# A change to a kernel

A Trainium2 kernel in raw Bass. Each change is traced through the code before it is run; then its result is given, and at the end why.

## The inputs

The reference program's inputs, by name, type and shape:

~~~text
x: float32 [2, 128, 64, 64]
L0_conv_g1: float32 [128]
L0_conv_be1: float32 [128]
L0_conv_g2: float32 [128]
L0_conv_be2: float32 [128]
L0_conv_g3: float32 [128]
L0_conv_be3: float32 [128]
L0_conv_g4: float32 [128]
L0_conv_be4: float32 [128]
L0_conv_qkv_w: float32 [384, 128]
L0_conv_qkv_b: float32 [384]
L0_conv_rpb: float32 [4, 13, 13]
L0_conv_proj_w: float32 [128, 128]
L0_conv_proj_b: float32 [128]
L0_conv_w1: float32 [128, 128]
L0_conv_bl1: float32 [128]
L0_conv_w2: float32 [128, 128]
L0_conv_bl2: float32 [128]
L0_conv_w3: float32 [128, 128]
L0_conv_bl3: float32 [128]
L1_attn_W: float32 [384, 128]
L1_attn_b: float32 [384]
L1_ffn_router_w: float32 [128, 8]
L1_ffn_router_b: float32 [8]
L1_ffn_expert_w: float32 [8, 128, 128]
L1_ffn_expert_b: float32 [8, 128]
~~~

## The kernel

This version passes the check below. Parts that the changes do not touch are left out, as marked.

~~~python
from contextlib import ExitStack
import numpy as np
import concourse.bass as bass
from concourse import mybir
F32 = mybir.dt.float32
BF16 = mybir.dt.bfloat16
ALU = mybir.AluOpType
ACT = mybir.ActivationFunctionType
AX_X = mybir.AxisListType.X
B, C, H, W = 2, 128, 64, 64
TOK = H * W
HEADS, DH, K = 4, 32, 7
GROUPS = 32
NE = 8
P = 128
R = K // 2
QR, QC = 4, 8
KR, KC = QR + 2 * R, QC + 2 * R
NK = KR * KC
PW = W + 2 * R
PADT = 4
YH = H + 2 * PADT
KH = H + 2 * R
# ... lines 24 to 26 left out
STRIPS = W // QC
# ... lines 28 to 31 left out
BLK = 512
BROWS = BLK // W
NBLK = B * TOK // BLK
T = BLK // P
FAR = -1.0e30
VEC = ["g1", "be1", "g2", "be2", "g3", "be3", "g4", "be4", "bq", "bk", "bv", "bp", "bl1", "bl3", "lbq", "lbk"]
# ... lines 38 to 50 left out
def build(nc, x, kept, prep, rows, rpb, laT, expw, rw, rb, expb, out):
    ctx = ExitStack()
    with ctx:
# ... lines 54 to 56 left out
        def ps(stack, name, shape=(P, 512), dt=F32):
            return stack.enter_context(nc.psum_tensor(name, list(shape), dt))
# ... lines 59 to 66 left out
        WP, ident, groupavg, center, causal = (keep[:, len(VEC) + k * P:len(VEC) + (k + 1) * P] for k in range(5))
# ... lines 68 to 78 left out
        Y = sb(ctx, "Y", [P, B, YH, PW])
# ... lines 80 to 88 left out
        with ExitStack() as mem:
# ... lines 90 to 149 left out
            def _(sp):
# ... lines 151 to 162 left out
                for cc, c0 in enumerate((0, QC, W - QC)):
                    for qc in range(QC):
                        start = min(max(c0 + qc - R, 0), W - K)
                        at, idx = start - (c0 - R), start - (c0 + qc) + K - 1
# ... lines 167 to 169 left out
                for rc, r0 in enumerate((0, QR, H - QR)):
                    for qr in range(QR):
                        start = min(max(r0 + qr - R, 0), H - K)
                        at, idx = start - (r0 - R), start - (r0 + qr) + K - 1
# ... lines 174 to 180 left out
            def _(pool):
# ... lines 182 to 185 left out
                for b in range(B):
                    nc.gpsimd.memset(Y[:, b, 0:PADT, :], 0.0).then_inc(pads_set, 1)
                    nc.gpsimd.memset(Y[:, b, PADT + H:YH, :], 0.0).then_inc(pads_set, 1)
                    nc.gpsimd.memset(Y[:, b, PADT:PADT + H, 0:R], 0.0).then_inc(pads_set, 1)
                    nc.gpsimd.memset(Y[:, b, PADT:PADT + H, R + W:PW], 0.0).then_inc(pads_set, 1)
                    nc.gpsimd.memset(KEY[:, b, 0:R, :], 0.0).then_inc(pads_set, 1)
                    nc.gpsimd.memset(KEY[:, b, R + H:KH, :], 0.0).then_inc(pads_set, 1)
                    nc.gpsimd.memset(KEY[:, b, R:R + H, 0:R], 0.0).then_inc(pads_set, 1)
                    nc.gpsimd.memset(KEY[:, b, R:R + H, R + W:PW], 0.0).then_inc(pads_set, 1)
# ... lines 195 to 217 left out
            def _(act):
# ... lines 219 to 229 left out
                def normalise(i, par, d):
                    j, b = shift(i, par + d)
                    if exists(j):
                        m = B * j + b
                        wait(act, r_turned, m - 1)
                        nc.scalar.activation(rslot[:, b, :], X[:, b, bass.ds(j * BLK, BLK)], ACT.Identity,
# ... lines 236 to 246 left out
                def store_y(i, par):
                    j, b = shift(i, par - 3)
                    if exists(j):
                        m = B * j + b
                        wait(act, y_turned, m + 1)
                        nc.scalar.activation(Y[:, b, bass.ds(j * BROWS + PADT, BROWS), R:R + W],
                                             TB[b][:].rearrange("p (r c) -> p r c", c=W), ACT.Copy).then_inc(y_stored, 1)
                def store_k(i, par):
                    j, b = shift(i, par - 4)
                    if exists(j):
                        m = B * j + b
                        wait(act, k_made, m + 1)
                        nc.scalar.activation(KEY[:, b, bass.ds(j * BROWS + R, BROWS), R:R + W],
                                             KP[b][:].rearrange("p (r c) -> p r c", c=W), ACT.Identity,
# ... lines 261 to 274 left out
            def _(dve):
# ... lines 276 to 336 left out
                def stats(i, par):
                    j, b = shift(i, par)
                    if exists(j):
                        m = B * j + b
                        wait(dve, r_turned, m + 1)
                        wait(dve, y_mv, T * (m - 1))
                        for t in range(T):
                            nc.vector.bn_stats(tstat[:, b, t, :], TA[par][:, t * P:(t + 1) * P]).then_inc(y_stats, 1)
                        wait(dve, y_ready, T // 2 * (m - 1))
                        wait(dve, y_nb, m - 1)
                        wait(dve, y_stats, T * (m + 1))
                        settle(dve, passed["dve"])
                        for t in range(T):
                            nc.vector.bn_aggr(tmv[:, b, t, :], tstat[:, b, t, :]).then_inc(y_mv, 1)
                        wait(dve, y_mv, T * m + T)
                        wait(dve, y_rstd, m - 1)
                        nc.vector.tensor_scalar_add(tve[:, b, :], tmv[:, b, :, 1], 1e-5).then_inc(y_ve, 1)
# ... lines 354 to 366 left out
                def steps(i):
                    for par in range(4):
                        apply(i, par)
                        stats(i, par)
# ... lines 371 to 374 left out
            def _(pe):
                mm = nc.tensor.matmul
# ... lines 377 to 379 left out
                mm(wq_be, wqkv_in[:, 0, :], v("be1"), start=True, stop=True)
                mm(wk_be, wqkv_in[:, 1, :], v("be1"), start=True, stop=True)
                mm(wv_be, wqkv_in[:, 2, :], v("be1"), start=True, stop=True)
                mm(w1_be, w123_in[:, 0, :], v("be2"), start=True, stop=True)
                mm(w3_be, w123_in[:, 2, :], v("be4"), start=True, stop=True).then_inc(prep_cols, 1)
                pe.wait_ge(w_scaled, 2)
                mm(w1c_ps, center, w1g[:], start=True, stop=True)
                mm(w3c_ps, center, w3g[:], start=True, stop=True).then_inc(prep_mat, 1)
                pe.wait_ge(cols_done, 5)
                mm(wp_bv, WP, bvc[:], start=True, stop=True).then_inc(prep_bv, 1)
                pe.wait_ge(w1c_done, 2)
                mm(wpz_ps, wp_in, w1c[:], start=True, stop=True).then_inc(prep_mat, 1)
                pe.wait_ge(bpc_done, 1)
                rp = row_ps.rearrange("p (k c) -> p k c", k=3)
                mm(rp[:, 0, :], bvc[:], WP, start=True, stop=True)
                mm(rp[:, 1, :], bpc[:], w1c[:], start=True, stop=True)
                mm(rp[:, 2, :], v("be3"), w123_in[:, 1, :], start=True, stop=True).then_inc(prep_rows, 1)
                pe.wait_ge(gn_mom, 2)
                pe.wait_ge(rows_done, 3)
                mm(gsum, groupavg, mom[:].rearrange("p b s -> p (b s)"), start=True, stop=True).then_inc(gn_avg, 1)
# ... lines 400 to 402 left out
                def turn_r(i, par):
                    j, b = shift(i, par)
                    if exists(j):
# ... lines 406 to 409 left out
                        for t in range(T):
                            ins = nc.tensor.transpose(TA[par][:, t * P:(t + 1) * P], rslot[:, b, t * P:(t + 1) * P], ident)
                        ins.then_inc(r_turned, 1)
                def turn_y(i, par):
                    j, b = shift(i, par - 2)
                    if exists(j):
# ... lines 416 to 419 left out
                        for t in range(T):
                            ins = nc.tensor.transpose(TB[b][:, t * P:(t + 1) * P], yn[:, b, t * P:(t + 1) * P], ident)
                        ins.then_inc(y_turned, 1)
                def keys(i, par):
                    j, b = shift(i, par - 4)
                    if exists(j):
# ... lines 426 to 428 left out
                        mm(KP[b][:], WK[:], Y[:, b, bass.ds(j * BROWS + PADT, BROWS), R:R + W],
# ... lines 430 to 436 left out
        with ExitStack() as mem:
# ... lines 438 to 440 left out
            S = sb(mem, "S", [P, 2, 2, NK])
# ... lines 442 to 475 left out
            def _(pool):
                nc.gpsimd.memset(FR[:], 0.0).then_inc(frames_zero, 1)
                def table(i, par, d, rc):
                    s, b, m = strip_at(i, par, d)
                    if exists(s):
# ... lines 481 to 483 left out
                        nc.gpsimd.tensor_copy(tcur[:, b, rc:rc + 1, :], tab[:, bass.ds(cls, 1), rc, :]).then_inc(table_ready, 1)
# ... lines 485 to 504 left out
            def _(dve):
                def strip(i, par, d):
                    s, b, m = strip_at(i, par, d)
                    if exists(s):
                        wait(dve, qv_made, 4 * (m - 1))
                        nc.vector.tensor_copy(ystrip[:, b], Y[:, b, :, bass.ds(s * QC, KC)]).then_inc(strip_ready, 1)
# ... lines 511 to 555 left out
            def _(act):
# ... lines 557 to 581 left out
                def store_attn(i, par, d):
                    s, b, m = strip_at(i, par, d)
                    if exists(s):
                        wait(act, pv_done, PAIRS * (m + 1))
                        wait(act, strip_ready, m + 3 if not isinstance(m, int) else min(m + 3, NSTRIP))
                        nc.scalar.activation(Y[:, b, PADT:PADT + H, bass.ds(s * QC + R, QC)],
# ... lines 588 to 604 left out
            def _(pe):
                mm = nc.tensor.matmul
                def queries(i, par, d):
                    s, b, m = strip_at(i, par, d)
                    if exists(s):
                        wait(pe, strip_ready, m + 1)
                        wait(pe, v_ready, 3 * m)
                        mm(QV[0][:], WQ[:], ystrip[:, b, PADT:PADT + H, R:R + QC], start=True, stop=True).then_inc(qv_made, 1)
                def values(i, par, d, group):
                    s, b, m = strip_at(i, par, d)
                    if exists(s):
# ... lines 616 to 619 left out
                        for c in range(VG):
                            ch = VG * group + c
                            ins = mm(QV[VBANK[group]][0:CHK, c * P:(c + 1) * P],
# ... lines 623 to 625 left out
                def scores(i, par, p, d):
                    s, b, m, pp, g = pair_at(i, par, p, d)
                    if exists(s):
                        wait(pe, q_ready, HEADS * (m + 1))
                        wait(pe, scored, 2 * (g - 1))
                        for t in range(2):
                            tile = 2 * pp + t
                            ins = mm(SP[pp % 2][:, t * NK:(t + 1) * NK],
                                     Q[:, b, tile].rearrange("p h q -> p (h q)"),
                                     KEY[:, b, QR * tile:QR * tile + KR, bass.ds(s * QC, KC)], start=True, stop=True)
                        ins.then_inc(s_made, 1)
                def turn(i, par, p, d):
                    s, b, m, pp, g = pair_at(i, par, p, d)
                    if exists(s):
                        wait(pe, normed, g + 1)
                        wait(pe, pt_ready, g - 1)
                        for c in range(2):
                            for t in range(2):
                                at = (2 * c + t) * P
                                ins = nc.tensor.transpose(PP[pp % 2][0:CHK, at:at + P],
                                                          FR[:, pp % 2, (2 * t + c) * CHK:(2 * t + c + 1) * CHK], ident)
                        ins.then_inc(p_turned, 1)
                def weigh(i, par, p, d):
                    s, b, m, pp, g = pair_at(i, par, p, d)
                    if exists(s):
# ... lines 651 to 654 left out
                        for h in range(HEADS):
                            hs = slice(h * DH, (h + 1) * DH)
                            for c in range(2):
                                ins = mm(OP[b][hs, 2 * NQ * pp:2 * NQ * (pp + 1)], V[:, b, pp + c, hs],
                                         PT[:, pp % 2, c, :, hs], start=c == 0, stop=c == 1, tile_position=(0, h * DH))
                        ins.then_inc(pv_done, 1)
                def steps(i):
                    for par in range(2):
                        for p in range(PAIRS):
                            turn(i, par, p, 0)
# ... lines 665 to 678 left out
        with ExitStack() as mem:
            per = {}
            def counter(name, n=1):
                s = sem(name)
                per[name] = (s, n)
                return s
            def done(eng, name, m, n=None):
                s, each = per[name]
                m = min(m, NBLK - 1) if isinstance(m, int) else m
                wait(eng, s, each * m + (each if n is None else n))
            LW = sb(mem, "LW", [P, 3, P])
            EW = sb(mem, "EW", [P, NE * P])
            RW = sb(mem, "RW", [P, NE])
            RB = sb(mem, "RB", [P, NE])
            EBX = sb(mem, "EBX", [T * NE, T, P])
            rank = sb(mem, "rank", [P, T, NE])
# ... lines 695 to 699 left out
            aslot = two("aslot")
            rslot2, xslot, rT, xn, xnT, u, uT, x1b = (
                one(n) for n in ("rslot2", "xslot", "rT", "xn", "xnT", "u", "uT", "x1b"))
            x1, t0, t1 = two("x1"), two("t0"), two("t1")
            tn, tnT, eq, ek, rq, rk, qf, kf, kt, am = (
                one(n) for n in ("tn", "tnT", "eq", "ek", "rq", "rk", "qf", "kf", "kt", "am"))
# ... lines 706 to 708 left out
            td, osum = one("td"), one("osum")
# ... lines 710 to 713 left out
            gate = two("gate", (T, NE))
            gateT = sb(mem, "gateT", [T * NE, B, P])
            lg, is1, w1_, first, lg2, is2, w2_, second, ga, gb = (
                two(n, (T, NE)) for n in ("lg", "is1", "wt1", "first", "lg2", "is2", "wt2", "second", "ga", "gb"))
            top1, best1, top2, best2, gap, e2, dn, g1, g2 = (
                two(n, (T,)) for n in ("top1", "best1", "top2", "best2", "gap", "e2", "dn", "gt1", "gt2"))
            NORMS = {2: "p", 3: "x1", 4: "u", 5: "t0", 6: "t1"}
# ... lines 721 to 728 left out
            M = [ps(mem, f"M{i}") for i in range(2)]
# ... lines 730 to 733 left out
            for name, n in dict(a_copied=1, r_made=1, x_made=1, rt_made=1, rT_ready=1, z1_made=1, xt_made=1, x1_ready=T, x1b_ready=1,
                                xn_ready=T, xn_turned=1, xnT_ready=1, z2_made=1, u_ready=1, u_turned=1, uT_ready=1,
                                z3_made=1, t0_ready=T, p_made=1, tn_ready=T, tn_turned=1, tnT_ready=1, q_made=1,
                                k_made3=1, v_made=1, e_ready=4, v_stored=1, f_ready=2, k_turned=1, kt_ready=1,
                                a_made=1, a_masked=1, num_made=T, state_made=T, state_ready=T, den_ready=2, rden_ready=1,
                                t1_ready=T, td_ready=T, td_turned=1, tdT_ready=1, logits_made=1, gated=1, e2_ready=1,
                                gate_steps=18, g_turned=1, gT_ready=1, eb_made=1, moe_made=2 * T, prods=4 * T, sums=2 * T,
                                chain=4 * T, base_ready=1, osum_ready=1, o_turned=1, oT_ready=1).items():
                counter(name, n)
            for k in NORMS:
                counter(f"stats{k}", T)
# ... lines 745 to 749 left out
            inc = lambda ins, name: ins.then_inc(per[name][0], 1)
            tile = lambda t: slice(t * P, (t + 1) * P)
            NPAIR = NBLK // B
            LAG = dict(pre=0, a=1, b=2, e=3, c=4, g=5, d=6, h=7, o=8)
# ... lines 754 to 766 left out
            def _(sp):
# ... lines 768 to 770 left out
                sp.dma_start(RB[:], rb.broadcast_to([P, NE])).then_inc(lw_in, 16)
                sp.wait_ge(ebx_zero, 1)
                for t in range(T):
                    sp.dma_start(EBX[t * NE:(t + 1) * NE, t, :], expb).then_inc(ebx_in, 16)
                def steps(i):
                    for par in range(2):
                        if s := stream(i, par, "o"):
                            j, b, m = s
                            done(sp, "oT_ready", m)
                            sp.dma_start(out[b][:, bass.ds(j * BLK, BLK)], oT[:, b, :]).then_inc(stored[b], 16)
# ... lines 781 to 784 left out
            def _(pool):
                tt = nc.gpsimd.tensor_tensor
                nc.gpsimd.memset(EBX[:], 0.0).then_inc(ebx_zero, 1)
# ... lines 788 to 792 left out
                for e in range(NE):
                    nc.gpsimd.memset(rank[:, :, e:e + 1], float(NE - e)).then_inc(preset, 1)
# ... lines 795 to 810 left out
                def sums(s, t):
                    if s:
# ... lines 813 to 816 left out
                        done(pool, "osum_ready", m - 2)
                        inc(tt(psum4[:, b, tile(t)], half[:, t % 2, 0, :], half[:, t % 2, 1, :], ALU.add), "sums")
                def steps(i):
                    for par in range(2):
                        pre, a, b_, e, c, g, d, h, o = (stream(i, par, n) for n in LAG)
                        rstd(3, b_, "xn_ready")
# ... lines 823 to 828 left out
                        rstd(2, a, "x1_ready")
                        if b_:
                            j, b, m = b_
                            done(pool, "xt_made", m - 1)
                            inc(tt(xslot[:, b, :], X[:, b, bass.ds(j * BLK, BLK)], b3[:].broadcast_to([P, BLK]), ALU.add),
                                "x_made")
                        sums(h, 3)
                        if h:
                            j, b, m = h
                            done(pool, "chain", m)
                            done(pool, "sums", m)
                            done(pool, "o_turned", m - 1)
                            inc(tt(osum[:, b, :], acc[:, b, :], psum4[:, b, :], ALU.add), "osum_ready")
# ... lines 842 to 844 left out
            def _(act):
                copy = lambda dst, src: nc.scalar.activation(dst, src, ACT.Copy)
# ... lines 847 to 853 left out
                                                     bias=nb[k][:, b, t:t + 1], scale=rs[k][:, b, t:t + 1]), name)
                def evacuate(s, dst, src, made, name, reader, depth=1):
                    if s:
                        j, b, m = s
                        done(act, made, m)
                        done(act, reader, m - depth)
                        inc(copy(dst[:, b, :], src[:]), name)
                def experts(s, t):
                    if s:
                        j, b, m = s
                        done(act, "gated", m)
                        done(act, "moe_made", m, 2 * t + 1)
                        if t >= 2:
                            done(act, "sums", m, 2 * (t - 2) + 1)
                        else:
                            done(act, "sums", m - 1, 2 * (t + 2) + 1)
                        for e in range(4):
                            inc(nc.scalar.activation(prod[:, t % 2, e, :], M[0][:, tile(e)], ACT.Copy,
                                                     scale=gate[:, b, t, e:e + 1]), "prods")
                def features(s, n, bank, made, bias, e, r):
                    if s:
                        j, b, m = s
                        bias = vec[:, VI[bias]:VI[bias] + 1]
                        done(act, made, m)
                        done(act, "f_ready", m - 1)
                        inc(nc.scalar.activation(e[:, b, :], bank[:], ACT.Exp, bias=bias), "e_ready")
                        inc(nc.scalar.activation(r[:, b, :], bank[:], ACT.Relu, bias=bias), "e_ready")
                def running(s, tiles):
                    if s:
                        j, b, m = s
                        for t in tiles:
                            done(act, "state_made", m, t + 1)
                            done(act, "num_made", m, t)
                            inc(copy(state[:, b, (t + 1) % 2, :], SPS[:, b * (P + 1):(b + 1) * (P + 1)]), "state_ready")
                def steps(i):
                    for par in range(2):
# ... lines 890 to 906 stand in the diff
                            done(act, "u_turned", m - 1)
                            done(act, "stats4", m - 1)
                            inc(nc.scalar.activation(u[:, b, :], G[2][:], ACT.Relu), "u_ready")
                        running(g, (2, 3))
                        experts(h, 0)
                        evacuate(e, uT, G[2], "u_turned", "uT_ready", "z3_made")
                        evacuate(c, tnT, G[0], "tn_turned", "tnT_ready", "v_made")
                        apply(3, b_, xn, x1, "xn_ready", "xn_turned")
                        experts(h, 1)
                        features(c, 0, G[0], "q_made", "lbq", eq, rq)
                        evacuate(d, tdT, G[3], "td_turned", "tdT_ready", "moe_made", depth=2)
                        features(c, 1, G[1], "k_made3", "lbk", ek, rk)
                        apply(6, g, td, t1, "td_ready", "td_turned")
                        experts(h, 2)
                        if c:
                            j, b, m = c
# ... lines 923 to 930 stand in the diff
                            done(act, "gate_steps", m, 13)
                            done(act, "gated", m - 2)
                            inc(nc.scalar.activation(e2[:, b, :], gap[:, b, :], ACT.Exp), "e2_ready")
                act.wait_ge(preset, 5)
                over_blocks(act, steps)
            @block.vector
            def _(dve):
                tt, stt, ts = nc.vector.tensor_tensor, nc.vector.scalar_tensor_tensor, nc.vector.tensor_scalar
                def stats(k, s, src, made, between=lambda: None):
                    if s:
                        j, b, m = s
                        done(dve, made, m)
                        done(dve, f"mv{k}", m - 2)
                        for t in range(T):
                            inc(nc.vector.bn_stats(bn[k][:, b, t, :], src(b, t)), f"stats{k}")
                            between()
                        done(dve, f"nb{k}" if k in nb else f"rs{k}", m - 2)
                        done(dve, f"stats{k}", m)
                        settle(dve, passed["dve"])
                        for t in range(T):
                            inc(nc.vector.bn_aggr(mvs[k][:, b, t, :], bn[k][:, b, t, :]), f"mv{k}")
                def experts(s, t, between=lambda: None):
                    if s:
                        j, b, m = s
                        done(dve, "moe_made", m, 2 * t + 2)
                        done(dve, "gated", m)
                        done(dve, "base_ready", m)
                        done(dve, "osum_ready", m - 2)
                    for e in range(4):
                        if s:
                            if e:
                                done(dve, "chain", m, 4 * t + e)
                            inc(stt(acc[:, b, tile(t)], M[1][:, tile(e)], gate[:, b, t, 4 + e:5 + e],
                                    (acc if e else base)[:, b, tile(t)], ALU.mult, ALU.add), "chain")
                        between()
                def gating(s, n):
# ... lines 967 to 969 left out
                    wide = lambda v: v[:, b, :].unsqueeze(2).broadcast_to([P, T, NE])
# ... lines 971 to 980 left out
                    if n == 0:
                        done(dve, "logits_made", m)
                        done(dve, "gated", m - 2)
                        done(dve, "e2_ready", m - 2)
                        ins = tt(lg[:, b], G[3][:, 0:T * NE].rearrange("p (t e) -> p t e", t=T),
                                 RB[:].unsqueeze(1).broadcast_to([P, T, NE]), ALU.add)
                    else:
                        done(dve, "gate_steps", m, n)
                    if 1 <= n <= 5:
                        ins = pick(n - 1, lg, top1, is1, w1_, best1, first)
                    elif n == 6:
                        ins = stt(lg2[:, b], first[:, b], -3.0e38, lg[:, b], ALU.mult, ALU.add)
                    elif 7 <= n <= 11:
                        ins = pick(n - 7, lg2, top2, is2, w2_, best2, second)
                    elif n == 12:
                        ins = tt(gap[:, b, :], top2[:, b, :], top1[:, b, :], ALU.subtract)
                    elif n == 13:
                        done(dve, "e2_ready", m)
                        ins = nc.vector.tensor_scalar_add(dn[:, b, :], e2[:, b, :], 1.0)
                    elif n == 14:
                        ins = nc.vector.reciprocal(g1[:, b, :], dn[:, b, :])
                    elif n == 15:
                        ins = tt(g2[:, b, :], g1[:, b, :], e2[:, b, :], ALU.mult)
                    elif n == 16:
                        ins = tt(ga[:, b], first[:, b], wide(g1), ALU.mult)
                    elif n == 17:
                        ins = tt(gb[:, b], second[:, b], wide(g2), ALU.mult)
                    elif n == 18:
                        done(dve, "prods", m - 2)
                        done(dve, "g_turned", m - 2)
                        done(dve, "chain", m - 2)
                        inc(tt(gate[:, b], ga[:, b], gb[:, b], ALU.add), "gated")
                        return
                    inc(ins, "gate_steps")
                LATE = 13
                def features(s, n, e, r, f):
                    if s:
                        j, b, m = s
                        done(dve, "e_ready", m, 2 * n + 2)
                        done(dve, "a_made", m - 1)
                        done(dve, "num_made", m - 1)
                        inc(stt(f[:, b, :], e[:, b, :], 1.0, r[:, b, :], ALU.min, ALU.add), "f_ready")
# ... lines 1023 to 1030 stand in the diff
                            done(dve, "z1_made", m)
# ... lines 1032 to 1052 stand in the diff
                            done(dve, "rden_ready", m - 2)
                            for n, bank in enumerate((G[3], G[4])):
                                inc(nc.vector.tensor_scalar_add(
                                    den[:, b, 2 * n:2 * n + 2],
                                    bank[:, 0:2 * (P + 1)].rearrange("p (t n) -> p t n", t=2)[:, :, P], 1e-6), "den_ready")
                            done(dve, "den_ready", m)
                            done(dve, "t1_ready", m - 2)
                            inc(nc.vector.reciprocal(rden[:, b, :], den[:, b, :]), "rden_ready")
                            done(dve, "rden_ready", m)
                            done(dve, "base_ready", m - 2)
                            done(dve, "td_ready", m - 2)
                            for t in range(T):
                                bank, at = (G[3], G[4])[t // 2], (t % 2) * (P + 1)
                                inc(stt(t1[:, b, tile(t)], bank[:, at:at + P], rden[:, b, t:t + 1], t0[:, b, tile(t)],
                                        ALU.mult, ALU.add), "t1_ready")
                        experts(h, 0)
                        stats(6, g, lambda b, t: t1[:, b, tile(t)], "t1_ready")
                        if e:
                            j, b, m = e
                            done(dve, "xt_made", m)
                            done(dve, "t0_ready", m - 1)
                            inc(tt(x1b[:, b, :], x1[:, b, :], G[1][:], ALU.add), "x1b_ready")
                            done(dve, "z3_made", m)
                            done(dve, "rs4", m)
                            done(dve, "x1b_ready", m)
                            done(dve, "t1_ready", m - 2)
                            for t in range(T):
                                inc(stt(t0[:, b, tile(t)], G[2][:, tile(t)], rs[4][:, b, t:t + 1], x1b[:, b, tile(t)],
                                        ALU.mult, ALU.add), "t0_ready")
                        experts(h, 1)
                        stats(5, e, lambda b, t: t0[:, b, tile(t)], "t0_ready")
                        features(c, 0, eq, rq, qf)
                        features(c, 1, ek, rk, kf)
                        n = 0
                        def gate_step():
                            nonlocal n
                            if n < LATE:
                                gating(d, n)
                                n += 1
                        experts(h, 2, gate_step)
# ... lines 1093 to 1106 stand in the diff
                            done(dve, "num_made", m - 1)
# ... lines 1108 to 1113 stand in the diff
                dve.wait_ge(lw_in, 64)
                dve.wait_ge(preset, 5 + NE)
                over_blocks(dve, steps)
            @block.tensor
            def _(pe):
                mm, turn = nc.tensor.matmul, nc.tensor.transpose
                def bias(bank, name):
                    mm(bank[:].rearrange("p (t n) -> p t n", t=T), ones3[:],
                       bias3[:, BIAS.index(name)].unsqueeze(1).broadcast_to([96, T, P]), start=True, stop=False,
                       skip_group_check=True)
                def linear(bank, src, b, w, last=True):
                    for t in range(T):
                        ins = mm(bank[:, tile(t)], src[:, b, tile(t)], w, start=False, stop=True, skip_group_check=True)
                    return ins
                def turned(s, bank, src, ready, released, name):
                    if s:
                        j, b, m = s
                        done(pe, ready, m)
                        released(m)
                        for t in range(T):
                            ins = turn(bank[:, tile(t)], src[:, b, tile(t)], ident)
                        inc(ins, name)
                def experts(s, t):
                    if s:
                        j, b, m = s
                        done(pe, "tdT_ready", m)
                        done(pe, "prods", m, 4 * t)
                        inc(mm(M[0][:], tdT[:, b, tile(t)], EW[:, 0:BLK], start=True, stop=True), "moe_made")
                        done(pe, "chain", m, 4 * t)
                        done(pe, "base_ready", m)
                        inc(mm(M[1][:], tdT[:, b, tile(t)], EW[:, BLK:], start=True, stop=True), "moe_made")
                def num(s, tiles):
                    if s:
                        j, b, m = s
                        mine = slice(b * (P + 1), (b + 1) * (P + 1))
                        for t in tiles:
                            out = (G[3], G[4])[t // 2][:, (t % 2) * (P + 1):(t % 2 + 1) * (P + 1)]
                            mm(out, am[:, b, tile(t)], va[:, b, t, :], start=True, stop=False)
                            if t:
                                done(pe, "state_ready", m, t)
                            else:
                                done(pe, "state_ready", m - 1)
                            inc(mm(SPS[:, mine], kt[:, b, tile(t)], va[:, b, t, :], start=False, stop=True,
                                   skip_group_check=True), "state_made")
                            inc(mm(out, qf[:, b, tile(t)], state[:, b, t % 2, :], start=False, stop=True), "num_made")
                def steps(i):
                    for par in range(2):
# ... lines 1161 to 1178 stand in the diff
                            done(pe, "a_masked", m)
                            done(pe, "v_stored", m)
                            done(pe, "gate_steps", m - 2, 1)
# ... lines 1182 to 1195 stand in the diff
                        experts(h, 0)
                        turned(e, G[2], u, "u_ready", lambda m: None, "u_turned")
                        turned(c, G[0], tn, "tn_ready", lambda m: done(pe, "rT_ready", m + 2), "tn_turned")
                        turned(e, G[1], xslot, "x_made", lambda m: done(pe, "x1_ready", m + 1), "xt_made")
                        if e:
                            j, b, m = e
                            done(pe, "uT_ready", m)
                            for t in range(T):
                                ins = mm(G[2][:, tile(t)], uT[:, b, tile(t)], W3[:], start=True, stop=True)
                            inc(ins, "z3_made")
                        experts(h, 1)
                        if c:
                            j, b, m = c
                            done(pe, "tnT_ready", m)
                            inc(mm(G[0][:], LW[:, 0, :], tnT[:, b, :], start=True, stop=True), "q_made")
                        turned(d, G[3], td, "td_ready", lambda m: done(pe, "t1_ready", m + 1), "td_turned")
                        if c:
                            j, b, m = c
                            done(pe, "x1b_ready", m + 1)
                            inc(mm(G[1][:], LW[:, 1, :], tnT[:, b, :], start=True, stop=True), "k_made3")
                        experts(h, 2)
                        if d:
                            j, b, m = d
                            done(pe, "tdT_ready", m)
                            for t in range(T):
                                ins = mm(G[3][:, t * NE:(t + 1) * NE], tdT[:, b, tile(t)], RW[:], start=True, stop=True)
                            inc(ins, "logits_made")
                        if c:
                            j, b, m = c
                            done(pe, "t1_ready", m - 1)
                            bias(G[4], "v")
                            inc(linear(G[4], tnT, b, LW[:, 2, :]), "v_made")
                        if a:
                            j, b, m = a
                            done(pe, "a_copied", m)
# ... lines 1231 to 1243 stand in the diff
                mm(SPS[:, 0:B * (P + 1)], ones3[:], zero3[:], start=True, stop=True).then_inc(state_zero, 1)
                pe.wait_ge(state_zero, 1)
                over_blocks(pe, steps)
def constants():
    eye = np.eye(P, dtype=np.float32)
    group = np.kron(np.eye(GROUPS), np.full((C // GROUPS, C // GROUPS), GROUPS / C)).astype(np.float32)
    center = (np.eye(P) - np.full((P, P), 1.0 / P)).astype(np.float32)
    causal = np.triu(np.ones((P, P), np.float32))
    return np.concatenate([eye, group, center, causal], axis=1)
def kernel(**inputs):
    import concourse.bacc as bacc
    from concourse.bass_utils import run_bass_kernel_spmd as run
    g = {k: np.asarray(v) for k, v in inputs.items()}
    L0, L1 = "L0_conv_", "L1_"
    qkvb, lab = g[L0 + "qkv_b"], g[L1 + "attn_b"]
    col = {**{n: g[L0 + n] for n in ("g1", "be1", "g2", "be2", "g3", "be3", "g4", "be4", "bl1", "bl3")},
           "bq": qkvb[0:C], "bk": qkvb[C:2 * C], "bv": qkvb[2 * C:], "bp": g[L0 + "proj_b"],
           "lbq": lab[0:C], "lbk": lab[C:2 * C]}
    side = lambda ws: np.stack([w.T for w in ws], axis=1)
    arrays = {
        "x": g["x"].reshape(B, C, TOK),
        "kept": np.concatenate([np.stack([col[n] for n in VEC], axis=1), g[L0 + "proj_w"].T, constants()], axis=1),
        "prep": side(np.split(g[L0 + "qkv_w"], 3) + [g[L0 + "w1"], g[L0 + "w2"], g[L0 + "w3"], g[L0 + "proj_w"].T]),
        "rows": np.stack([g[L0 + "proj_b"], g[L0 + "bl2"], lab[2 * C:]])[None],
        "rpb": g[L0 + "rpb"],
        "laT": side(np.split(g[L1 + "attn_W"], 3)),
        "expw": g[L1 + "ffn_expert_w"].transpose(1, 0, 2).reshape(C, NE * C),
        "rw": g[L1 + "ffn_router_w"],
        "rb": g[L1 + "ffn_router_b"].reshape(1, NE),
        "expb": g[L1 + "ffn_expert_b"],
    }
    arrays = {k: np.ascontiguousarray(v) for k, v in arrays.items()}
    nc = bacc.Bacc("TRN2", target_bir_lowering=False, num_devices=1)
    args = {k: nc.dram_tensor("in_" + k, v.shape, mybir.dt.from_np(v.dtype), kind="ExternalInput").ap()
            for k, v in arrays.items()}
# ... lines 1279 to 1281 left out
    return r.results[0]["out"].reshape(B, C, H, W)
~~~

## The check

Each version is built for the chip and then run in the instruction-level simulator with its race detector on. The run must end, and the outputs must be finite and agree with the reference within bounds. A version can fail by a data race, a semaphore race, a deadlock, NaN or inf, wrong values, a read of memory that it has not written, or a refusal by the build. The simulator fills memory that was never written with NaN and refuses most reads of bytes that still belong to an earlier tile.

## Change 1, to the kernel above

~~~diff
--- before.py
+++ after.py
@@ -890,17 +890,17 @@
                         pre, a, b_, e, c, g, d, h, o = (stream(i, par, n) for n in LAG)
                         evacuate(b_, rT, G[0], "rt_made", "rT_ready", "x1_ready")
                         evacuate(e, xnT, G[2], "xn_turned", "xnT_ready", "z2_made")
+                        running(g, (0, 1))
+                        if h:
+                            j, b, m = h
+                            done(act, "g_turned", m)
+                            done(act, "eb_made", m - 2)
+                            inc(copy(gateT[:, b, :], M[1][0:T * NE, 0:P]), "gT_ready")
                         if o:
                             j, b, m = o
                             done(act, "o_turned", m)
                             wait(act, stored[b], 16 * j)
                             inc(copy(oT[:, b, :], G[4][:]), "oT_ready")
-                        if h:
-                            j, b, m = h
-                            done(act, "g_turned", m)
-                            done(act, "eb_made", m - 2)
-                            inc(copy(gateT[:, b, :], M[1][0:T * NE, 0:P]), "gT_ready")
-                        running(g, (0, 1))
                         if e:
                             j, b, m = e
                             done(act, "z2_made", m)
@@ -923,8 +923,8 @@
                             done(act, "v_made", m)
                             done(act, "num_made", m - 2)
                             inc(copy(va[:, b, :, 0:P], G[4][:].rearrange("p (t n) -> p t n", t=T)), "v_stored")
+                        evacuate(c, kt, G[0], "k_turned", "kt_ready", "state_made")
                         experts(h, 3)
-                        evacuate(c, kt, G[0], "k_turned", "kt_ready", "state_made")
                         apply(5, e, tn, t0, "tn_ready", "tn_turned")
                         if d:
                             j, b, m = d
@@ -1023,8 +1023,10 @@
                 def steps(i):
                     for par in range(2):
                         pre, a, b_, e, c, g, d, h, o = (stream(i, par, n) for n in LAG)
-                        for n in range(LATE, per["gate_steps"][1] + 1):
-                            gating(h, n)
+                        late = list(range(LATE, per["gate_steps"][1] + 1))
+                        def late_gate_step():
+                            if late:
+                                gating(h, late.pop(0))
                         if b_:
                             j, b, m = b_
                             done(dve, "rT_ready", m)
@@ -1032,21 +1034,30 @@
                             done(dve, "rs2", m)
                             done(dve, "xn_ready", m - 2)
                             done(dve, "x1b_ready", m - 2)
-                            for t in range(T):
+                        for t in range(T):
+                            if b_:
                                 inc(stt(x1[:, b, tile(t)], G[1][:, tile(t)], rs[2][:, b, t:t + 1], rT[:, b, tile(t)],
                                         ALU.mult, ALU.add), "x1_ready")
-                        stats(3, b_, lambda b, t: x1[:, b, tile(t)], "x1_ready")
+                            late_gate_step()
+                        stats(3, b_, lambda b, t: x1[:, b, tile(t)], "x1_ready", late_gate_step)
+                        while late:
+                            late_gate_step()
                         if a:
                             j, b, m = a
                             done(dve, "rt_made", m - 1)
                             inc(ts(rslot2[:, b, :], X[:, b, bass.ds(j * BLK, BLK)], gn_scale[:, b:b + 1],
                                    res_bias[:, b:b + 1], ALU.mult, ALU.add), "r_made")
-                        stats(4, e, lambda b, t: u[:, b, tile(t)], "u_ready")
+                        if pre:
+                            j, b, m = pre
+                            done(dve, "z1_made", m - 2)
+                            inc(nc.vector.tensor_copy(aslot[:, b, :].rearrange("p (r c) -> p r c", c=W),
+                                                      Y[:, b, bass.ds(j * BROWS + PADT, BROWS), R:R + W]), "a_copied")
                         if h:
                             j, b, m = h
                             done(dve, "eb_made", m)
                             done(dve, "chain", m - 2)
                             inc(tt(base[:, b, :], t1[:, b, :], M[1][:], ALU.add), "base_ready")
+                        stats(4, e, lambda b, t: u[:, b, tile(t)], "u_ready")
                         if g:
                             j, b, m = g
                             done(dve, "num_made", m)
@@ -1093,14 +1104,6 @@
                         stats(2, a, lambda b, t: G[2][:, tile(t)], "p_made", gate_step)
                         while n < 8:
                             gate_step()
-                        experts(h, 3, gate_step)
-                        gate_step()
-                        if pre:
-                            j, b, m = pre
-                            done(dve, "z1_made", m - 2)
-                            inc(nc.vector.tensor_copy(aslot[:, b, :].rearrange("p (r c) -> p r c", c=W),
-                                                      Y[:, b, bass.ds(j * BROWS + PADT, BROWS), R:R + W]), "a_copied")
-                        gate_step()
                         if c:
                             j, b, m = c
                             done(dve, "a_made", m)
@@ -1108,6 +1111,9 @@
                             inc(tt(am[:, b, :].rearrange("p (t n) -> p t n", t=T),
                                    G[1][:].rearrange("p (t n) -> p t n", t=T),
                                    causal.unsqueeze(1).broadcast_to([P, T, P]), ALU.mult), "a_masked")
+                        experts(h, 3, gate_step)
+                        gate_step()
+                        gate_step()
                         gate_step()
                         while n < LATE:
                             gate_step()
@@ -1161,18 +1167,12 @@
                         pre, a, b_, e, c, g, d, h, o = (stream(i, par, n) for n in LAG)
                         turned(b_, G[0], rslot2, "r_made", lambda m: done(pe, "kt_ready", m - 3), "rt_made")
                         turned(e, G[2], xn, "xn_ready", lambda m: done(pe, "stats2", m + 1), "xn_turned")
-                        turned(o, G[4], osum, "osum_ready", lambda m: done(pe, "v_stored", m + 3), "o_turned")
                         if b_:
                             j, b, m = b_
                             done(pe, "a_copied", m)
                             done(pe, "a_masked", m - 3)
                             bias(G[1], "z1")
                             inc(linear(G[1], aslot, b, WPZ[:]), "z1_made")
-                        if h:
-                            j, b, m = h
-                            done(pe, "gated", m)
-                            done(pe, "chain", m - 1)
-                            inc(turn(M[1][0:T * NE, 0:P], gate[:, b].rearrange("p t e -> p (t e)"), ident), "g_turned")
                         if g:
                             j, b, m = g
                             done(pe, "kt_ready", m)
@@ -1182,14 +1182,20 @@
                         num(g, (0, 1))
                         if h:
                             j, b, m = h
-                            done(pe, "gT_ready", m)
-                            inc(mm(M[1][:], gateT[:, b, :], EBX[:].rearrange("p t n -> p (t n)"), start=True, stop=True),
-                                "eb_made")
+                            done(pe, "gated", m)
+                            done(pe, "chain", m - 1)
+                            inc(turn(M[1][0:T * NE, 0:P], gate[:, b].rearrange("p t e -> p (t e)"), ident), "g_turned")
+                        turned(o, G[4], osum, "osum_ready", lambda m: done(pe, "v_stored", m + 3), "o_turned")
                         if e:
                             j, b, m = e
                             done(pe, "xnT_ready", m)
                             bias(G[2], "z2")
                             inc(linear(G[2], xnT, b, W2[:]), "z2_made")
+                        if h:
+                            j, b, m = h
+                            done(pe, "gT_ready", m)
+                            inc(mm(M[1][:], gateT[:, b, :], EBX[:].rearrange("p t n -> p (t n)"), start=True, stop=True),
+                                "eb_made")
                         if g:
                             done(pe, "oT_ready", g[2] - 3)
                         num(g, (2, 3))
@@ -1231,13 +1237,13 @@
                             done(pe, "t0_ready", m - 2)
                             bias(G[2], "p")
                             inc(linear(G[2], aslot, b, WP), "p_made")
-                        experts(h, 3)
                         turned(c, G[0], kf, "f_ready", lambda m: None, "k_turned")
                         if c:
                             j, b, m = c
                             for t in range(T):
                                 ins = mm(G[1][:, tile(t)], kf[:, b, tile(t)], qf[:, b, tile(t)], start=True, stop=True)
                             inc(ins, "a_made")
+                        experts(h, 3)
                 pe.wait_ge(lw_in, 64)
                 pe.wait_ge(ebx_in, 64)
                 pe.wait_ge(preset, 5)
~~~

### Trace

1. The hunks.
- ACT top: `running(g, (0, 1))` and the `gateT` copy (M[1]) move ahead of the `oT` copy (G[4]).
- ACT end: `evacuate(c, kt, G[0], ...)` moves ahead of `experts(h, 3)`.
- DVE top: late gating steps 13..18 become `late_gate_step`.
- DVE: those steps are interleaved with the `x1` writes and `stats(3)`. The `aslot` copy moves up, and `stats(4)` moves behind `base_ready`.
- DVE end: `a_masked` moves ahead of `experts(h, 3)`.
- PE top: the order becomes rt, xn, z1, num(0,1), `g_turned`, `o_turned`, z2, `eb_made`, num(2,3).
- PE end: `k_turned` and `a_made` move ahead of `experts(h, 3)`.

2. Indexing. One half-step n (one `par`) gives each stream m = n − LAG: pre=n, a=n−1, b=n−2, e=n−3, c=n−4, g=n−5, d=n−6, h=n−7, o=n−8. The definition of `stream` is left out. The existing waits fit this: `kt_ready` m−3 for b_ is c of step n−1. b alternates with m.

3. Names in the new DVE loop. `late_gate_step` calls `gating`, which has its own scope, so `b` in the loop stays b_'s. `inc(stt(x1...` is guarded by `if b_`. Four calls in the loop give steps 13..16, and `between` in `stats(3)` gives 17 and 18. Without b_, `stats` skips and `while late` drains the rest. Counts per block are unchanged. Each step still does `done(dve, "gate_steps", m, n)`, and step 18 waits for 18. The `x1` waits now come before the gating steps. Step 13 waits for `e2_ready`(h), made at the end of ACT step n−1, so it is met.

4. Is there a cycle at the top of a step? DVE `x1` waits for `rT_ready`(b_), ACT's first op, and for `z1_made`, PE's third group. z1 waits for `a_copied`(n−2) and `a_masked`(n−5), both from earlier steps. PE num(0,1) waits for `state_ready` from ACT `running(0,1)`, now third on ACT, behind two evacuations fed by PE's first two turns. `num_made` t=0 is issued before PE waits for `state_ready` m,1. PE `g_turned` waits for `gated`(h), which DVE makes inside `stats(3)` needing, among others, the above plus `prods`, `g_turned` and `chain` at m−2. ACT then copies gateT, then oT after `o_turned`. PE z2 needs `xnT_ready`, `eb_made` needs `gT_ready`, and num(2,3) needs `oT_ready` (g−3 = n−8). All of these precede on ACT. No cycle.

5. Middle of DVE. The `aslot` copy waits for `z1_made` m−2 = n−2, made early in this step. `base_ready` waits for `eb_made`. `stats(4)` waits for `u_ready`, which needs `z2_made`, and PE issues that before `eb_made`. Both are reachable.

6. The moved `aslot` write (pre, m=n, slot b = parity of n). The earlier readers of that slot hold block n−2: `linear(G[2], aslot, b, WP)` as stream a in step n−1, and `linear(G[1], aslot, ...)` as b_ in step n. The wait `done(dve, "z1_made", m - 2)` covers the second. The first precedes it on PE, and the Trainium skill, "TensorE: Matmul & The Clock Gate", states that matmuls end in program order. DVE also waited for `p_made`(n−2) in `stats(2, a, ...)` of step n−1. In step n, p reads block n−1, the other slot, and it waits for `a_copied`. For n=0 and 1 nothing has read the slot yet. Closed.

7. G[4] and `o_turned`. Previous users are ACT's `va` copy (c of step n−1, m=n−5), covered by `v_stored` m+3, and DVE's `t1` read in step n−1, which PE's `done(pe, "t1_ready", m - 1)` before `bias(G[4], "v")` covers. On the tail, with c absent (n−1 ≥ 20), g runs up to n=20 and o up to 23. At n=21, `o_turned`(13) follows DVE reads of G[4] for g=15 in step 20. In step 20, `turned(d, G[3], ...)` with d=14 waits for `t1_ready` m+1 = 15, which orders it. num(0,1) writes G[3] and SPS, not G[4], so moving the turn behind it adds no conflict. The oT read is still guarded by `oT_ready` before num(2,3).

8. G[3] for num(0,1), now earlier relative to `gated`. The last reader is gating step 0 of d in step n−1 (m=n−7). The retained `done(pe, "gate_steps", m - 2, 1)` with g=n−5 names exactly that block. When g is absent, num is skipped.

9. M[1]. `g_turned` waits for `chain` m−1 in full, which covers DVE `experts(h, 3)` of the previous step. `eb_made` waits for `gT_ready`. `experts(h, 0)` on M[1] waits for `base_ready`. The gateT overwrite waits for `eb_made` m−2. All of these waits moved together with their blocks.

10. SPS and `state`. `running` keeps its waits. ACT reads SPS after `state_made` t+1, and the next PE write waits for `state_ready` t. At t=0 the wait is for `state_ready` m−1, the other batch's columns of the same bank, made in step n−1. The bank is ordered.

11. G[0] at `k_turned`, released by `lambda m: None`. The last reader is ACT `features(c, 0, G[0])`. `f_ready` m in full (2) follows DVE features 1, which waits for `e_ready` m,4, so it is covered. `a_made` writes G[1], whose last reader is `features(c, 1, G[1])`, covered by the same wait. The dropped predecessor `experts(h, 3)` carried waits on `prods`, `chain`, `tdT_ready` and `base_ready`. None of these concerns G[0], G[1], kf or qf.

12. ACT `kt` evacuation. It waits for `k_turned`(c) and for `state_made` m−1 in full (g of this step, num(2,3)). PE reaches `k_turned` after p, whose waits (`t0_ready` from this step, `a_copied`(n−1) from step n−1) are met earlier. DVE features precede `experts(h, 2)`, so they do not depend on this evacuation. ACT `experts(h, 3)` then waits for `moe_made` m,7. PE issues that after `prods` m,12 from ACT `experts(h, 2)`, which comes earlier. No cycle.

13. DVE `a_masked`. It waits for `a_made` and `num_made` m−1, then reads G[1]. PE `a_made` now precedes PE `experts(h, 3)`, which needs `chain` m,12 from DVE `experts(h, 2)`, earlier on DVE. DVE `experts(h, 3)` waits for `moe_made` m,8, which is reachable. The next G[1] writer, z1, waits for `a_masked` m−3. Gate steps: 8 are done before, then 4 in `experts` and the rest capped by `n < LATE`, so 13 in total.

14. G[2]. `stats(4)` reads SBUF `u`. `xn_turned` waits for `stats2`, and z2 waits for `xnT_ready`. `u_turned` waits for `u_ready`. The overwrite of `u` waits for `stats4` m−1. The Pool order is partly left out. Its printed waits need `stats(4)`-derived values only within the step, and DVE's newly earlier ops (`aslot` copy, `base`) do not wait on Pool. ACT's `experts(h, 0)` comes after `u_ready` on ACT. PE reaches `eb_made` without any Pool result from this step: `osum_ready`(n−8) comes from step n−1.

15. PSUM flags. z1 and z2 keep each bias with its linear group. Each num group on G[3] or G[4] opens and closes before the next. No transpose lands inside an open group in the same bank.

16. Weighing. No cycle and no uncovered access was found in the printed lines. The riskiest new access is the early `aslot` write, closed by `done(dve, "z1_made", m - 2)` together with the earlier `p_made` wait. The forecast is a pass.

Verdict before the run: it passes the check (chance of passing: 82 in 100).

### Result

The version failed with a data race.

~~~text
PsumBankConflict: PSUM bank conflict (core 0): DVE READ(G2) and the earlier PE WRITE(G2) both use PSUM bank 2, partitions 0-31, and nothing orders them: the earlier instruction is PE instruction #2128 and engine DVE is only synchronized with PE instructions through #2115.
Prior Instruction I-9205 :  PE Matmult out=[dt.float32@G2_set+256:[[512, 128], [1, 128]]] in=[dt.float32@keep_set+16:[[656, 128], [1, 128]], dt.float32@aslot_set+768:[[1024, 128], [1, 128]]] start_tensor_calc=False stop_tensor_calc=True tile_size=(128, 128) tile_position=(0, 0) 
Current Instruction I-6473 : DVE BNStats wait:S[p_made]>=1 out=[dt.float32@bn2_set:[[48, 128], [1, 6]]] in=[dt.float32@G2_set:[[512, 128], [1, 128]]]  update:S[stats2]++1
~~~

## Trying a fix

The reader is DVE: a BNStats on `G2` into `bn2` at offset 0, waiting for `p_made` >= 1, so `stats(2, a, ...)` of block 0. The prior instruction is PE #2128, which reads `aslot` at 768 = 512 + 256, so slot 1, tile 2: the `p` of block 1 in half-step 2. DVE is synchronized only through PE #2115. The missing edge is from that read to that write. PE waits there for `a_copied` m = 1. Before the change, that copy stood behind `stats(2, ...)` of block 0 in half-step 1; the moved `aslot` copy now precedes it. From half-step 3 on, `xn_turned` waits for `stats2` m+1, but in half-step 2 stream e is absent. PE needs `stats2` of block m-1 before writing `p`. A wait there keeps the copy early; z1, z3 and the tail turns have other ordering.

~~~diff
--- before.py
+++ after.py
@@ -1236,4 +1236,5 @@
                             done(pe, "a_copied", m)
                             done(pe, "t0_ready", m - 2)
+                            done(pe, "stats2", m - 1)
                             bias(G[2], "p")
                             inc(linear(G[2], aslot, b, WP), "p_made")
~~~

`stats2` counts T per block, so the wait asks for T * m: zero for block 0, and all four reads of block 0 before `p` of block 1. Those reads belong to DVE's previous half-step and need only the previous `p_made`, so no cycle arises. Later the wait repeats what `xn_turned` already obtained. The remaining risk is a second lost ordering among the many moved blocks, or one in left-out lines; a pass is likely. Chance of passing: 84 in 100.

The patched version passed the check.

The run confirms that the wait removes the reported conflict and that no other fault shows in the simulator; the patched version was not run on a chip. The patch cures the fault: at m = 1 PE needs this order, and later blocks already have it. The `aslot` copy stays early and no part of the change is given up. The forecast's "need only the previous `p_made`" is false: `stats` also waits for `mv2` at m−2, an earlier DVE count, and the reads stand behind DVE's earlier instructions of that half-step and their waits. There is still no cycle: the patched run ended.

## Why change 1 failed

A count orders a later write behind a read only if the increment comes with or after that read, on the reader's engine or through a chain of waits. `a_copied` did so from its old place. A chip could be harmed (not run): the Trainium skill, "PSUM — Partial Sum Buffer", states that two engines on one bank and quadrant at the same time collide even on disjoint columns, and the bias matmul overwrites the whole bank.

The trace in hindsight. Step 6 checked only what guards the moved write ("The wait `done(dve, "z1_made", m - 2)` covers the second") and closed. It never asked what `a_copied` had ordered from its old place.

Step 14 visited G[2] and noted "`xn_turned` waits for `stats2`", assuming that wait always runs. `turned` does nothing unless `if s:` holds. No step listed the p write as a G[2] writer. Step 12 called its waits "met earlier", which tests for deadlock only.

Running half-steps 1 and 2 by hand would have shown it. PE's printed waits in half-step 2 that name a block are on `r_made` for block 0 and `a_copied` for blocks 0 and 1, and DVE increments all of them before `stats(2)` of block 0. Step 16's "uncovered access" search therefore missed one. The patched version adds the wait that step 14 took for granted.

To carry over. When an instruction that increments a semaphore moves earlier on its engine, list the reads and writes it used to follow and check each waiter's later accesses to the same memory against them. In a pipeline of lagged streams, repeat this for the first and last trips, where a stream that carries the steady-state wait may be skipped.
